# A change to a kernel

A Trainium2 kernel in raw Bass. Each change is traced through the code before it is run; then its result is given, and at the end why.

## The inputs

The reference program's inputs, by name, type and shape:

~~~text
x: float32 [2, 48, 48, 512]
L0_conv_W_qkv: float32 [512, 1536]
L0_conv_b_qkv: float32 [1536]
L0_conv_rpb: float32 [8, 13, 13]
L0_conv_W_proj: float32 [512, 512]
L0_conv_b_proj: float32 [512]
L1_conv_Wq: float32 [512, 512]
L1_conv_Wk: float32 [512, 512]
L1_conv_Wv: float32 [512, 512]
L1_conv_Wo: float32 [512, 512]
L1_conv_rel_pos_bias: float32 [95, 8]
L1_conv_particle_rel_pos_bias: float32 [31, 8]
~~~

## The kernel

This version passes the check below. Parts that the changes do not touch are left out, as marked.

~~~python
from contextlib import ExitStack
import numpy as np
import concourse.bass as bass
from concourse import mybir
F32 = mybir.dt.float32
F32R = mybir.dt.float32r
ALU = mybir.AluOpType
ACT = mybir.ActivationFunctionType
AX = mybir.AxisListType
B = 2
HW = 48
T = HW * HW
C = 512
P = 128
KC = C // P
NT = T // P
CH = 384
NCH = T // CH
EPS = 1e-5
BIG = 1e30
D0 = 32
H0 = P // D0
G0 = 2
SCALE0 = float(D0) ** -0.5
KS = 7
QR, QW = 8, 16
BR, BW = 4, 22
BAND = BR * BW
NB = HW // BR
CW = HW // QW
# ... lines 31 to 33 left out
PADR, PADC = 23, 43
OFFR, OFFC = 5, 15
TTW = 16 * 28
RUN = 15 * PADC + 28
# ... lines 38 to 43 left out
NU = HW + 3
KGW = NU * HW
NG = 2 * G0 + G1
CREDIT = 8
RING = 4
def chunks_of(keys):
# ... lines 50 to 60 stand in the diff
        _who = "a" if len(EVC) % 5 in (0, 2) else "d"
        EVC[_n, _c] = (_who, len(EVC) % 2)
        EVC_TOTAL[_who] += 1
def na_tiles():
    out = []
    for cw in range(CW):
# ... lines 67 to 79 left out
NTAB = len(NA_TABLES)
V_RING = T // (KC * BAND)
TAB_RING = 3
def build(nc, a):
    ctx = ExitStack()
    with ctx:
        def sb(name, shape, dt=F32):
            return ctx.enter_context(nc.sbuf_tensor(name, shape, dt))
        def sem(name):
            return ctx.enter_context(nc.semaphore(name))
        def overlay(*choices):
            made, largest = [], max(choices, key=lambda c: sum(int(np.prod(s[1][1:])) for s in c))
            for c in choices:
                if c is not largest:
                    with ExitStack() as scope:
                        made += [scope.enter_context(nc.sbuf_tensor(n, s, d)) for n, s, d in c]
            made += [sb(n, s, d) for n, s, d in largest]
            return {t.name: t for t in made}
        def dram(name, shape):
            return nc.dram_tensor(name, shape, F32).ap()
        res_d = dram("res_d", (P, KC, T))
        rpb_d = dram("rpb_d", (8, PADR, PADC))
# ... lines 102 to 116 stand in the diff
                     ("tab", [P, TAB_RING, 16, BW], F32)])
        KG0, TT, tmpt, tab = o["KG0"], o["TT"], o["tmpt"], o["tab"]
        KG = [KG0, KG1]
        Wg = sb("Wg", [P, KC, 3 * P])
        Wo = sb("Wo", [P, KC, C])
        Pb = sb("Pb", [P, T])
        PT = sb("PT", [P, 2, 512])
        ident = sb("ident", [P, P])
# ... lines 125 to 130 left out
        bqkv = sb("bqkv", [P, 2 * G0, 3])
# ... lines 132 to 134 left out
        mv = sb("mv", [P, KC, 2])
        gm = sb("gm", [P, KC])
        dv = sb("dv", [P, KC])
        sd = sb("sd", [P, KC])
        rstd = sb("rstd", [P, KC])
        cmax = sb("cmax", [P, 8])
# ... lines 141 to 151 stand in the diff
        s_const = sem("s_const")
        s_dram = sem("s_dram")
        s_set = sem("s_set")
        s_setp = sem("s_setp")
# ... lines 156 to 162 left out
        s_vd = sem("s_vd")
        s_bs = sem("s_bs")
        s_gp = sem("s_gp")
# ... lines 166 to 171 stand in the diff
        s_lo = sem("s_lo")
        s_vw = sem("s_vw")
        s_pv = sem("s_pv")
        s_pe = sem("s_pe")
        s_stk = [sem(f"s_stk{i}") for i in range(2)]
# ... lines 177 to 182 left out
        n_ex = sem("n_ex")
        n_tp = sem("n_tp")
        n_ev = sem("n_ev")
# ... lines 186 to 197 stand in the diff
                         "tp",
                         "eva",
                         "evd",
                         "pv",
                         "dn",
# ... lines 203 to 216 left out
        def hold(eng, semaphore, value):
            eng.wait_ge(semaphore, value)
            eng.sem_inc(s_held, 1)
# ... lines 220 to 256 left out
        def group_index(kind, b, g):
            return b * NG + g + {"na": 0, "self": G0, "causal": 2 * G0}[kind]
        def v_banks(kind):
# ... lines 260 to 265 stand in the diff
        def v_base(kind, b, g):
# ... lines 267 to 273 stand in the diff
                "na": g * (H0 // 2 * STK_NA),
                "self": g * (H0 // 2 * STK_SELF) + G0 * H0 // 2 * STK_NA,
                "causal": g * (H1 // 2 * STK_C) + G0 * H0 // 2 * (STK_NA + STK_SELF)}[kind]
        @block.sync
        def _(sp):
            def setup():
                consts = [(ident, a["ident"]), (avg, a["avg"]), (rowm, a["rowm"]), (colm, a["colm"]),
                          (bqkv, a["bqkv"]), (bproj, a["bproj"])]
                for dst, src in consts:
                    sp.dma_start(dst.ap(), src).then_inc(s_const, 16)
                sp.dma_start(YT[:, 0, 0:3 * P], a["qoh"]).then_inc(s_const, 16)
                sp.dma_start(YT[:, 1, 0:P], a["rev"]).then_inc(s_const, 16)
                sp.dma_start(YT[:, 2, 0:NU], a["tmask"]).then_inc(s_const, 16)
                n = a["relp"].shape[1]
                sp.dma_start(YT[0:8, 14, 0:n], a["relp"]).then_inc(s_const, 16)
# ... lines 289 to 330 left out
            def stack(j, slot, with_q):
                r = slice(D0 * j, D0 * j + D0)
                for i, src in enumerate((KH, KL, KH, KL)):
                    sp.dma_start(KST[D0 * i:D0 * i + D0, slot, :].bitcast(F32), src[r, :].bitcast(F32))\
                        .then_inc(s_stk[slot], 16)
                if with_q:
                    for i, src in enumerate((QH, QH, QL, QL)):
                        sp.dma_start(QS[D0 * i:D0 * i + D0, slot, :].bitcast(F32), src[r, :].bitcast(F32))\
                            .then_inc(s_stk[slot], 16)
# ... lines 340 to 342 left out
            def na(b, g):
                n0 = b * (G0 * H0 * NT) + g * (H0 * NT)
                h0 = b * (G0 * H0) + g * H0
                for j in range(H0):
                    if j >= 2:
                        hold(sp, n_sc, n0 + NT * (j - 1))
                        hold(sp, n_tab, (h0 + (j - 1)) * NTAB)
                    stack(j, j % 2, True)
                    sp.dma_start(TT[:, j % 2], tt_d[bass.ds(g * H0 + j, 1)].rearrange(
                        "o p (r c) -> p (o r) c", c=28)).then_inc(n_tt[j % 2], 16)
                stacks_end("na", b, g, H0 // 2 * STK_NA)
# ... lines 354 to 383 stand in the diff
                    for i, src in enumerate((KH, KL)):
                        sp.dma_start(KST[D1 * i:D1 * i + D1, j, :].bitcast(F32), src[r, :].bitcast(F32))\
                            .then_inc(s_stk[j], 16)
                    for i in range(2):
                        sp.dma_start(QS[D1 * i:D1 * i + D1, j, :].bitcast(F32), QH[r, :].bitcast(F32))\
                            .then_inc(s_stk[j], 16)
                stacks_end("causal", b, g, H1 // 2 * STK_C)
            def outp(b, layer):
                n0 = b * (2 * NCH * KC) + layer * NCH * KC
# ... lines 393 to 410 left out
        def _(pe):
            def mm(*args, **kw):
                return nc.tensor.matmul(*args, skip_group_check=True, **kw)
# ... lines 414 to 472 left out
            def na(b, g):
                n0 = b * (G0 * H0 * NT) + g * (H0 * NT)
                with pe.Fori(0, H0 // 2) as hp:
                    m0 = n0 + hp * (2 * NT)
                    total = 2 * NT
                    def scores(n, base=0):
                        slot, (t, cw, cls, lo, nb) = (n // NT) % 2, NA_TILES[n % NT]
                        if n % NT == 0:
                            pe.wait_ge(s_stk[slot], stk_base("na", b, g) + hp * STK_NA + STK_NA)
                        pe.wait_ge(n_ad, m0 + (CREDIT + n - RING + 1))
                        keys = KST[:, slot, :].rearrange("p (r c) -> p r c", c=HW)[
                            :, lo * BR:(lo + nb) * BR, COL0[cw]:COL0[cw] + BW]
                        bank = SC[:, (n % RING) * 512:(n % RING) * 512 + nb * BAND]
                        mm(bank, QS[:, slot, t * P:(t + 1) * P], keys, start=True, stop=True)\
                            .then_inc(n_sc, 1)
                    def pv(n):
                        t, cw, cls, lo, nb = NA_TILES[n % NT]
                        pe.wait_ge(n_ev, m0 + (n + 1))
                        pe.wait_ge(n_nr, m0 + (CREDIT + n - 1))
                        for k in range(nb):
                            last = mm(OV_NA[n % 2], PT[0:BAND, n % 2, k * P:(k + 1) * P],
                                      Vb[0:BAND, cw * NB + lo + k, :],
                                      start=(k == 0), stop=(k == nb - 1))
                        last.then_inc(n_pv, 1)
                    for n in range(2):
                        scores(n)
                    for n in range(total):
# ... lines 500 to 503 left out
                        for k in range(nb):
                            last = nc.tensor.transpose(TP[0:BAND, n % 2, k * P:(k + 1) * P],
                                                       Pb[:, (n % 4) * 512 + k * BAND:(n % 4) * 512 + (k + 1) * BAND],
                                                       ident[:, :])
                        last.then_inc(n_tp, 1)
                        if n >= 1:
                            pv(n - 1)
                    pv(total - 1)
            def transposes(chunk, slot, s, at):
                k0, w = chunk
                for k in range(0, w, P):
                    r = min(P, w - k)
# ... lines 516 to 571 stand in the diff
                tiles = [(j, i) for j in range(H1) for i in range(NT)]
                sc0 = gi * (H1 * L1_PER_HEAD)
                t0 = gi * (H1 * NT)
                ex = 0
                ev = {"a": 0, "d": 0}
                def scores(n, c):
                    j, i = tiles[n]
                    o, w = L1_CHUNKS[i][c]
                    if i == 0 and c == 0:
                        pe.wait_ge(s_stk[j], stk_base("causal", b, g) + STK_C)
                        pe.wait_ge(c_kg, gi * H1 + (j + 1))
                    r = slice(D1 * j, D1 * j + D1)
                    q = slice(i * P, (i + 1) * P)
                    bank = SC[:, o:o + w]
                    u = (HW - 1 - i * P // HW) * HW + o
                    mm(bank, QS[:, j, q], KST[:, j, o:o + w], start=True, stop=False)
                    mm(bank, QL[r, q], KH[r, o:o + w], start=False, stop=False)
                    mm(bank, qoh[:, i % 3, :], KG[j][:, u:u + w], start=False, stop=True)\
                        .then_inc(s["sc"], 1)
                def pv(n, c):
                    j, i = tiles[n]
                    if c == 0 :
                        pe.wait_ge(s["nr"], t0 + (n + CREDIT))
                    who, slot = EVC[n, c]
                    ev[who] += 1
                    pe.wait_ge(s["ev" + who], gi * EVC_TOTAL[who] + ev[who])
                    o, w = L1_CHUNKS[i][c]
                    for k in range(0, w, P):
                        rows = min(P, w - k)
                        end = o + k + rows == causal_keys(i)
                        last = mm(OV[:, 0:P], PT[0:rows, slot, k:k + P], V[0:rows, (o + k) // P, :], start=(o + k == 0), stop=end)
                    if end:
                        last.then_inc(s["pv"], 1)
# ... lines 605 to 607 left out
                for n, (j, i) in enumerate(tiles):
                    here = len(L1_CHUNKS[i])
                    ahead = len(L1_CHUNKS[tiles[n + 1][1]]) if n + 1 < len(tiles) else 0
                    for c in range(max(here, ahead)):
                        if c < here:
                            ex += 1
                            pe.wait_ge(s["ex"], sc0 + ex)
# ... lines 615 to 621 left out
                pv(*behind)
            def outp(b, layer):
                n0 = b * (2 * NCH) + layer * NCH
                pe.wait_ge(s_wo, b * 32 + 16 * (layer + 1))
                for c in range(NCH):
                    for t in range(3):
# ... lines 628 to 636 stand in the diff
                products(b, layer, NCH - 1)
            def products(b, layer, c):
                n0 = b * (2 * NCH) + layer * NCH
                pe.wait_ge(s_oy, n0 * 3 + 3 * (c + 1))
                for m in range(KC):
                    n = c * KC + m
                    if n >= 4:
                        pe.wait_ge(s_oa, n0 * KC + (CREDIT + n - 3))
                    for k in range(KC):
                        last = mm(SC[:, (n % 4) * 512:(n % 4) * 512 + CH], Wo[:, k, m * P:(m + 1) * P],
                                  yT[:, c % 2, k, :], start=(k == 0), stop=(k == KC - 1))
                    last.then_inc(s_om, 1)
            def final(b):
                for t in range(NT):
                    if t >= 2:
                        pe.wait_ge(s_fe, b * NT + (t - 1))
                    for k in range(KC):
                        last = nc.tensor.transpose(TP[:, t % 2, k * P:(k + 1) * P],
                                                   XN[:, k, t * P:(t + 1) * P], ident[:, :])
                    last.then_inc(s_ft, 1)
            run_phases(pe, setup, load, norm, proj, na, selfa, causal, outp, final)
        @block.scalar
        def _(act):
            def setup():
                act.sem_inc(s_xe, CREDIT)
# ... lines 662 to 667 stand in the diff
            def load(b):
                for t in range(0, NT, 2):
                    act.wait_ge(s_xt, b * NT + (t + 1))
                    if t:
                        act.wait_ge(s_xe, b * NT + (CREDIT + t))
                    nc.scalar.activation(XN[:, :, t * P:(t + 1) * P],
                                         TP[:, t % 2, :].rearrange("p (k n) -> p k n", k=KC),
                                         ACT.Copy).then_inc(s_xe, 1)
            def norm(b, layer):
                d0 = b * 2 + layer
                act.wait_ge(s_st, d0 * 6 + 5)
                nc.scalar.activation(sd[:, :], dv[:, :], ACT.Sqrt, bias=epst[:, 0:1]).then_inc(s_sq, 1)
            def proj(kind, b, g):
                gi = group_index(kind, b, g)
                for n in range(2 * NCH):
                    c, m = n // 2, 1 - n % 2
                    act.wait_ge(s_pq, gi * (2 * NCH) + (n + 1))
                    src = SC[:, (n % 3) * 512:(n % 3) * 512 + CH]
                    dst = (QH, KH)[m][:, c * CH:(c + 1) * CH]
# ... lines 687 to 690 left out
                    bias = bsel[:, m:m + 1]
                    if n == 0:
                        nc.scalar.activation(bsel[:, :], bqkv[:, bass.ds(g + row, 1), :].rearrange(
                            "p o n -> p (o n)"), ACT.Copy).then_inc(s_bs, 1)
                        act.wait_ge(s_bs, (b * (2 * G0) + g + (row + 1)))
                    if kind == "na" and m == 0:
                        dst = dst.rearrange("p (w r c) -> p w r c", w=CW, c=QW)
                        src = src.rearrange("p (r w c) -> p w r c", w=CW, c=QW)
                    nc.scalar.activation(dst, src, ACT.Identity, bias=bias).then_inc(s_hi, 1)
                v0 = v_base(kind, b, g)
                for n, (t0, w) in enumerate(v_banks(kind)):
                    if n % 2:
                        continue
# ... lines 704 to 713 stand in the diff
                    m0 = n0 + hp * (2 * NT)
                    def copy(n):
                        nb = NA_TILES[n % NT][4]
                        act.wait_ge(n_tp, m0 + (n + 1))
                        nc.scalar.activation(PT[0:BAND, n % 2, 0:nb * P], TP[0:BAND, n % 2, 0:nb * P],
                                             ACT.Copy).then_inc(n_ev, 1)
                    for n in range(2 * NT):
                        w = NA_TILES[n % NT][4] * BAND
                        act.wait_ge(n_nm, m0 + (n + 1))
                        p = Pb[:, (n % 4) * 512:(n % 4) * 512 + w]
                        nc.scalar.activation(p, p, ACT.Exp, bias=nmax[:, n % RING:n % RING + 1],
                                             accum_out=rsum[:, n % RING, 0:1]).then_inc(n_ex, 1)
                        if n:
# ... lines 727 to 752 stand in the diff
                tp0 = gi * (H1 * L1_PER_HEAD)
                t0 = gi * (H1 * NT)
                tp = 0
                pending = None
                def copy(n, c, count):
                    who, slot = EVC[n, c]
                    if who == "a":
                        w = -(-L1_CHUNKS[n % NT][c][1] // P) * P
                        act.wait_ge(s["tp"], tp0 + count)
                        nc.scalar.activation(PT[:, slot, 0:w], TP[:, slot, 0:w], ACT.Copy)\
                            .then_inc(s["eva"], 1)
                for n in range(H1 * NT):
                    i = n % NT
                    act.wait_ge(s["nm"], t0 + (n + 1))
                    act.wait_ge(s["dn"], t0 + (n + CREDIT - 1))
                    for c, (o, w) in enumerate(L1_CHUNKS[i]):
                        nc.scalar.activation(Pb[:, o:o + w], SC[:, o:o + w], ACT.Exp,
                                             bias=nmax[:, n % 2:n % 2 + 1],
                                             accum_out=rsum[:, n % 2, c:c + 1]).then_inc(s["ex"], 1)
# ... lines 772 to 775 left out
            def outp(b, layer):
                n0 = b * (2 * NCH) + layer * NCH
                for c in range(NCH):
                    for t in range(3):
                        n = 3 * c + t
                        act.wait_ge(s_op, n0 * 3 + (n + 1))
                        if t == 0 and c >= 2:
                            act.wait_ge(s_om, n0 * KC + KC * (c - 1))
# ... lines 784 to 796 stand in the diff
            def final(b):
                for t in range(0, NT, 2):
                    act.wait_ge(s_ft, b * NT + (t + 1))
                    if t:
                        act.wait_ge(s_fe, b * NT + t)
                    nc.scalar.activation(YT[:, t, :], TP[:, t % 2, :], ACT.Copy).then_inc(s_fe, 1)
            run_phases(act, setup, load, norm, proj, na, selfa, causal, outp, final)
        @block.vector
        def _(dve):
# ... lines 806 to 870 left out
            def proj(kind, b, g):
                gi = group_index(kind, b, g)
                for n in range(2 * NCH):
# ... lines 874 to 878 left out
                    if kind == "na" and m == 0:
                        src = src.rearrange("p (r w c) -> p w r c", w=CW, c=QW)
                        hi = hi.rearrange("p (w r c) -> p w r c", w=CW, c=QW)
                        lo = lo.rearrange("p (w r c) -> p w r c", w=CW, c=QW)
                    if kind == "causal":
                        ins = nc.vector.tensor_tensor(lo, src, hi.bitcast(F32), ALU.subtract)
                    else:
                        parts = [(lo, src, hi)] if kind != "na" or m else [
                            (lo[:, w], src[:, w], hi[:, w]) for w in range(CW)]
                        for lo_, src_, hi_ in parts:
                            ins = nc.vector.scalar_tensor_tensor(
                                out=lo_, in0=src_, scalar=bsel[:, m:m + 1], in1=hi_.bitcast(F32),
                                op0=ALU.add, op1=ALU.subtract)
                    ins.then_inc(s_lo, 1)
                v0 = v_base(kind, b, g)
                for n, (t0, w) in enumerate(v_banks(kind)):
                    if n % 2 == 0:
# ... lines 896 to 905 stand in the diff
                    m0 = n0 + hp * (2 * NT)
                    k0 = (b * (G0 * H0) + g * H0 + hp * 2) * NTAB
                    def norm_out(n):
                        e, t = n % RING, NA_TILES[n % NT][0]
                        dve.wait_ge(n_pv, m0 + (n + 1))
# ... lines 911 to 917 stand in the diff
                        tb = (n // NT) * NTAB + NA_TABLE_OF[n % NT]
                        if n >= 3:
                            norm_out(n - 3)
                        dve.wait_ge(n_sc, m0 + (n + 1))
                        hold(dve, n_tab, k0 + (tb + 1))
                        w = nb * BAND
                        nc.vector.tensor_tensor_reduce(
# ... lines 925 to 927 left out
                            op0=ALU.add, op1=ALU.max, accum_out=cmax[:, n % 2:n % 2 + 1]).then_inc(n_ad, 1)
                        dve.wait_ge(n_ad, m0 + (CREDIT + n + 1))
                        nc.vector.tensor_scalar(nmax[:, n % RING:n % RING + 1], cmax[:, n % 2:n % 2 + 1], -1.0, None,
                                                ALU.mult).then_inc(n_nm, 1)
                    for n in range(2 * NT - 3, 2 * NT):
                        norm_out(n)
            def negate_max(s, e, chunks, count):
                dve.wait_ge(s["cm"], count)
                nc.vector.tensor_reduce(nmax[:, e:e + 1], cmax[:, 0:chunks], AX.X, ALU.max, negate=True)\
                    .then_inc(s["nm"], 1)
            def finish(s, e, chunks, count, exps, mine, out):
                dve.wait_ge(s["ex"], exps)
                nc.vector.tensor_reduce(den[:, e:e + 1], rsum[:, e, 0:chunks], AX.X, ALU.add)\
                    .then_inc(s["dn"], 1)
                dve.wait_ge(s["dn"], count + CREDIT)
                nc.vector.reciprocal(rden[:, e:e + 1], den[:, e:e + 1]).then_inc(s["rd"], 1)
                dve.wait_ge(s["rd"], count)
                dve.wait_ge(s["pv"], count)
# ... lines 946 to 991 stand in the diff
                sc0 = gi * (H1 * L1_PER_HEAD)
                t0 = gi * (H1 * NT)
                for j in range(H1):
                    ps = PS[:, bass.ds(g * H1 + j, 1), :].to_broadcast([P, NU, HW])
                    ts = TS[:, bass.ds(g * H1 + j, 1), :].rearrange("p o u -> p u o").to_broadcast([P, NU, HW])
                    nc.vector.tensor_tensor(KG[j].ap().rearrange("p (u n) -> p u n", n=HW), ps, ts, ALU.add)\
                        .then_inc(c_kg, 1)
                sc = [0]
                def chunk_max(n, c):
                    o, w = L1_CHUNKS[n % NT][c]
                    sc[0] += 1
                    dve.wait_ge(s["sc"], sc0 + sc[0])
                    nc.vector.tensor_reduce(cmax[:, c:c + 1], SC[:, o:o + w], AX.X, ALU.max)\
                        .then_inc(s["cm"], 1)
                def out_of(n):
                    i, j = n % NT, n // NT
                    exps = j * L1_PER_HEAD + sum(len(L1_CHUNKS[x]) for x in range(i + 1))
                    finish(s, n % 2, len(L1_CHUNKS[i]), t0 + (n + 1), sc0 + exps, slice(j * D1, (j + 1) * D1),
                           YT[:, i, bass.ds(g * P + j * D1, D1)])
# ... lines 1011 to 1023 left out
                                nc.vector.tensor_copy(PT[:, slot, 0:w], TP[:, slot, 0:w]).then_inc(s["evd"], 1)
# ... lines 1025 to 1031 left out
            def outp(b, layer):
                n0 = b * (2 * NCH * KC) + layer * NCH * KC
                for c in range(NCH):
                    for m in range(KC):
# ... lines 1036 to 1039 left out
                        src = SC[:, (n % 4) * 512:(n % 4) * 512 + CH].rearrange("p (r c) -> p r c", c=HW)
# ... lines 1041 to 1044 left out
                        else:
                            nc.vector.tensor_tensor(dst, src, add, ALU.add).then_inc(s_oa, 1)
            def final(b):
                for t in range(1, NT, 2):
                    dve.wait_ge(s_ft, b * NT + (t + 1))
                    dve.wait_ge(s_fe, b * NT + t)
                    nc.vector.tensor_copy(YT[:, t, :], TP[:, t % 2, :]).then_inc(s_fe, 1)
            run_phases(dve, setup, load, norm, proj, na, selfa, causal, outp, final)
        @block.gpsimd
        def _(pool):
            def proj(kind, b, g):
                gi = group_index(kind, b, g)
                hold(pool, s_w, gi * 16 + 16)
# ... lines 1058 to 1063 stand in the diff
                        if t >= V_RING:
                            hold(pool, s_pv, v0 + ((t - V_RING) // 4 + 1))
                        cw, rb = t // NB, t % NB
                        grid = XN.ap().rearrange("p k (r c) -> p k r c", c=HW)
# ... lines 1068 to 1070 left out
            def na(b, g):
                h0 = b * (G0 * H0) + g * H0
                n0 = b * (G0 * H0 * NT) + g * (H0 * NT)
                for j in range(H0):
                    hold(pool, n_tt[j % 2], (b * G0 + g) * (H0 // 2 * 16) + (j // 2 + 1) * 16)
                    for x, (cw, cls, nb, n) in enumerate(NA_TABLES):
# ... lines 1077 to 1079 left out
                        nr = nb * BR
# ... lines 1081 to 1113 left out
        first = min(max(q - KS // 2, 0), HW - KS)
# ... lines 1115 to 1117 left out
        for cls, (q0, w0) in enumerate(((0, 0), (QR, QR - BR), (HW - QR, HW - QR - BR))):
# ... lines 1119 to 1135 left out
    bqkv = arr["L0_conv_b_qkv"].reshape(2, 3, 2, P).transpose(3, 0, 2, 1).reshape(P, 2 * G0, 3)
# ... lines 1137 to 1147 left out
~~~

## The check

Each version is built for the chip and then run in the instruction-level simulator with its race detector on. The run must end, and the outputs must be finite and agree with the reference within bounds. A version can fail by a data race, a semaphore race, a deadlock, NaN or inf, wrong values, a read of memory that it has not written, or a refusal by the build. The simulator fills memory that was never written with NaN and refuses most reads of bytes that still belong to an earlier tile.

## Change 1, to the kernel above

~~~diff
--- before.py
+++ after.py
@@ -50,11 +50,16 @@
     return [(c, min(512, keys - c)) for c in range(0, keys, 512)]
 SELF_CHUNKS = chunks_of(T)
 NC0 = len(SELF_CHUNKS)
+UT = CH // P
+UNITS = H0 * T // CH
+NM = UT * NC0
+PAIRS = NT // 2
+M_AT = [range(0, 3)] + [range(2 * p + 1, 2 * p + 3) for p in range(1, 7)] + [range(0)] * 2
+MT_AT = {3: 0, 6: 1, 8: 2}
 def causal_keys(i):
     return ((P * (i + 1) - 1) // HW + 1) * HW
 L1_CHUNKS = [chunks_of(causal_keys(i)) for i in range(NT)]
 L1_PER_HEAD = sum(len(c) for c in L1_CHUNKS)
-EVA0 = (0, 2)
 EVC, EVC_TOTAL = {}, {"a": 0, "d": 0}
 for _n in range(H1 * NT):
     for _c in range(len(L1_CHUNKS[_n % NT])):
@@ -102,15 +107,19 @@
         tt_d = dram("tt_d", (8, P, TTW))
         part_d = dram("part_d", (8, 2 * HW - 1))
         XN = sb("XN", [P, KC, T])
-        YT = sb("YT", [P, NT, C])
+        o = overlay([("YT", [P, NT, C], F32)],
+                    [("YA", [P, NT, G0 * P], F32), ("YC", [P, G0, T], F32)])
+        YT, YA, YC = o["YT"], o["YA"], o["YC"]
         QH, QL = sb("QH", [P, T], F32R), sb("QL", [P, T], F32R)
         KH, KL = sb("KH", [P, T], F32R), sb("KL", [P, T], F32R)
         o = overlay([("KST", [P, 2, T], F32R), ("QS", [P, 2, T], F32R)],
                     [("yT", [P, 2, KC, CH], F32)])
         KST, QS, yT = o["KST"], o["QS"], o["yT"]
         o = overlay([("Vb", [P, CW * NB, P], F32)],
+                    [("VX", [P, NT, H0, 2 * D0], F32)],
                     [("V", [P, NT, P], F32), ("KG1", [P, KGW], F32R)],
                     [("res", [P, 2, CH], F32)])
+        VX = o["VX"]
         Vb, V, KG1, res = o["Vb"], o["V"], o["KG1"], o["res"]
         o = overlay([("KG0", [P, KGW], F32R)],
                     [("TT", [P, 2, 16, 28], F32), ("tmpt", [P, 16, 28], F32),
@@ -141,11 +150,17 @@
         nmax = sb("nmax", [P, RING])
         rsum = sb("rsum", [P, RING, 8])
         den = sb("den", [P, 2])
+        um = sb("um", [P, 2])
+        MM = sb("MM", [P, 2, D0], F32R)
+        rec = sb("rec", [D0, CH])
         rden = sb("rden", [P, RING])
         bsel = sb("bsel", [P, 3])
         SC = ctx.enter_context(nc.psum_tensor("SC", [P, 5 * 512], F32))
         TP = ctx.enter_context(nc.psum_tensor("TP", [P, 2, 512], F32))
         OV = ctx.enter_context(nc.psum_tensor("OV", [P, 512], F32))
+        ST = SC[:, 0:4 * 512].rearrange("p (s k n) -> p s k n", s=2, k=2)
+        AM = [SC[:, 4 * 512:5 * 512], TP[:, 0, :]]
+        MT = TP[0:D0, 1, :]
         OV_NA = [OV[:, 0:P], SC[:, 4 * 512:4 * 512 + P]]
         s_bar = sem("s_bar")
         s_held = sem("s_held")
@@ -166,6 +181,7 @@
         s_sq = sem("s_sq")
         s_w = sem("s_w")
         s_ws = sem("s_ws")
+        s_one = sem("s_one")
         s_wo = sem("s_wo")
         s_pq = sem("s_pq")
         s_hi = sem("s_hi")
@@ -186,12 +202,23 @@
         n_pv = sem("n_pv")
         n_rd = sem("n_rd")
         n_nr = sem("n_nr")
+        f_q = [sem(f"f_q{i}") for i in range(3)]
+        f_am = sem("f_am")
+        f_cm = sem("f_cm")
+        f_um = sem("f_um")
+        f_mh = sem("f_mh")
+        f_ml = sem("f_ml")
+        f_mt = sem("f_mt")
+        f_mr = sem("f_mr")
+        f_st = sem("f_st")
+        f_ex = sem("f_ex")
+        f_pv = sem("f_pv")
+        f_rd = sem("f_rd")
+        f_nr = sem("f_nr")
         dense = {}
-        for k in "fc":
+        for k in "c":
             dense[k] = {n: sem(f"{k}_{n}") for n in
-                        ("q0",
-                         "q1",
-                         "sc",
+                        ("sc",
                          "cm",
                          "nm",
                          "ex",
@@ -260,6 +287,12 @@
             n = CW * NB if kind == "na" else NT
             return [(t, min(4, n - t)) for t in range(0, n, 4)]
         V_IMG = G0 * len(v_banks("na")) + (G0 + G1) * len(v_banks("self"))
+        def v_copy(kind, n, t0, w):
+            src = SC[:, (3 + n % 2) * 512:(3 + n % 2) * 512 + w * P]
+            if kind == "self":
+                return VX[:, t0:t0 + w, :, 0:D0], src.rearrange("p (t h n) -> p t h n", h=H0, n=D0)
+            src = src.rearrange("p (t n) -> p t n", n=P)
+            return (Vb[0:BAND, t0:t0 + w, :], src[0:BAND]) if kind == "na" else (V[:, t0:t0 + w, :], src)
         def band_tokens(t):
             return Pb[:, (t % V_RING) * KC * BAND:(t % V_RING + 1) * KC * BAND].rearrange(
                 "p (k n) -> p k n", k=KC)
@@ -267,7 +300,7 @@
             per = len(v_banks(kind))
             return b * V_IMG + g * per + {"na": 0, "self": G0 * len(v_banks("na")),
                                           "causal": G0 * (len(v_banks("na")) + per)}[kind]
-        STK_NA, STK_SELF, STK_C = 8 * 16, 4 * 16, 4 * 16
+        STK_NA, STK_SELF, STK_C = 8 * 16, 3 * 16, 4 * 16
         STK_IMG = G0 * H0 // 2 * (STK_NA + STK_SELF) + G1 * H1 // 2 * STK_C
         def stk_base(kind, b, g):
             return b * STK_IMG + {
@@ -354,30 +387,30 @@
                 for slot in range(2):
                     hold(sp, n_tt[slot], (b * G0 + g + 1) * (H0 // 2 * 16))
             def selfa(b, g):
-                s = dense["f"]
-                t0 = (b * G0 + g) * (H0 * NT)
-                def queries(j, i, waits=True):
-                    r = slice(D0 * j, D0 * j + D0)
-                    for e in range(2):
-                        if waits:
-                            hold(sp, s["sc"], (t0 + i * 2 + (NT * j + e - 1)) * NC0)
-                        for k, src in enumerate((QH, QH, QL, QL)):
-                            sp.dma_start(QS[D0 * k:D0 * k + D0, 0, e * P:(e + 1) * P].bitcast(F32),
-                                         src[r, bass.ds(i * 2 * P + e * P, P)].bitcast(F32))\
-                                .then_inc(s[f"q{e}"], 16)
-                queries(0, 0, waits=False)
-                stack(0, 0, False)
-                for j in range(H0):
-                    if j:
-                        queries(j, 0)
-                    queries(j, 1)
-                    if j + 1 < H0:
-                        stack(j + 1, (j + 1) % 2, False)
-                    with sp.Fori(2, NT // 2) as i:
-                        queries(j, i)
+                u0 = (b * G0 + g) * UNITS
+                def keys(j):
+                    for i, src in enumerate((KH, KL, KH)):
+                        sp.dma_start(KST[D0 * i:D0 * i + D0, j % 2, :].bitcast(F32),
+                                     src[D0 * j:D0 * j + D0, :].bitcast(F32)).then_inc(s_stk[j % 2], 16)
+                def queries(u):
+                    j, c, slot = u // NCH, u % NCH, u % 3
+                    for i, src in enumerate((QH, QH, QL)):
+                        sp.dma_start(QS[D0 * i:D0 * i + D0, 0, slot * CH:(slot + 1) * CH].bitcast(F32),
+                                     src[D0 * j:D0 * j + D0, c * CH:(c + 1) * CH].bitcast(F32))\
+                            .then_inc(f_q[slot], 16)
+                queries(0)
+                keys(0)
+                queries(1)
+                queries(2)
+                keys(1)
+                for u in range(3, UNITS):
+                    hold(sp, f_st, (u0 + (u - 2)) * PAIRS)
+                    queries(u)
+                    if u % NCH == 2 and u // NCH + 1 < H0:
+                        keys(u // NCH + 1)
                 stacks_end("self", b, g, H0 // 2 * STK_SELF)
-                for e in range(2):
-                    hold(sp, s[f"q{e}"], (t0 + H0 * NT) * 32)
+                for slot in range(3):
+                    hold(sp, f_q[slot], (b * G0 + g + 1) * (UNITS // 3 * 48))
             def causal(b, g):
                 for j in range(H1):
                     r = slice(D1 * j, D1 * j + D1)
@@ -516,56 +549,63 @@
                     last = nc.tensor.transpose(TP[0:r, slot, k:k + P], Pb[:, k0 + k:k0 + k + r], ident[:, :])
                 last.then_inc(s["tp"], 1)
             def selfa(b, g):
-                s = dense["f"]
-                t0 = (b * G0 + g) * (H0 * NT)
-                k0 = stk_base("self", b, g)
-                def scores(t, head, e, c):
-                    if c == 0:
-                        pe.wait_ge(s[f"q{e}"], (t0 + t - e) * 32 + 64)
-                        for slot in range(2):
-                            pe.wait_ge(s_stk[slot], k0 + (head + 1 + (1 - slot)) // 2 * STK_SELF)
-                    o, w = SELF_CHUNKS[c]
-                    ins = mm(SC[:, o:o + w], QS[:, 0, e * P:(e + 1) * P], KST.ap().rearrange(
-                        "p s t -> p (s t)")[:, bass.ds((head % 2) * T + o, w)], start=True, stop=True)
-                    ins.then_inc(s["sc"], 1)
-                def pv(t, head, e, c, n_a, n_d):
-                    if c == 0:
-                        pe.wait_ge(s["nr"], t0 + t + CREDIT)
-                    if c in EVA0:
-                        pe.wait_ge(s["eva"], n_a)
-                    else:
-                        pe.wait_ge(s["evd"], n_d)
-                    o, w = SELF_CHUNKS[c]
-                    for k in range(0, w, P):
-                        last = mm(OV[:, 0:P], PT[:, (e * NC0 + c) % 2, k:k + P], V[:, (o + k) // P, :],
-                                  start=(o + k == 0), stop=(o + k == T - P))
-                    if c == NC0 - 1:
-                        last.then_inc(s["pv"], 1)
-                def counts(t, c):
-                    na_ = sum(1 for x in EVA0 if x <= c)
-                    return (t0 + t) * len(EVA0) + na_, (t0 + t) * (NC0 - len(EVA0)) + (c + 1 - na_)
-                def pair(i, first, last):
-                    for e in range(2):
-                        t = i * 2 + e
-                        head = t // NT
-                        for c in range(NC0):
-                            pe.wait_ge(s["ex"], (t0 + t) * NC0 + (c + 1))
-                            transposes(SELF_CHUNKS[c], (e * NC0 + c) % 2, s, None)
-                            if not (last and e == 1):
-                                scores(t + 1, (t + 1) // NT, 1 - e, c)
-                            if c > 0:
-                                pv(t, head, e, c - 1, *counts(t, c - 1))
-                            elif not (first and e == 0):
-                                pv(t - 1, (t - 1) // NT, 1 - e, NC0 - 1, *counts(t - 1, NC0 - 1))
-                pairs = H0 * NT // 2
-                for c in range(NC0):
-                    scores(0, 0, 0, c)
-                pair(0, True, False)
-                with pe.Fori(1, pairs - 1) as i:
-                    pair(i, False, False)
-                pair(pairs - 1, False, True)
-                t = H0 * NT - 1
-                pv(t, H0 - 1, 1, NC0 - 1, *counts(t, NC0 - 1))
+                gi = b * G0 + g
+                u0 = gi * UNITS
+                def maximum(u, n):
+                    slot, j = u % 3, u // NCH
+                    if n == 0:
+                        pe.wait_ge(f_q[slot], gi * (UNITS // 3 * 48) + (u // 3 + 1) * 48)
+                        if u % NCH == 0:
+                            pe.wait_ge(s_stk[j % 2], stk_base("self", b, g) + (j // 2 + 1) * STK_SELF)
+                    pe.wait_ge(f_cm, (u0 + u) * NM + (CREDIT + n - 1))
+                    i, (o, w) = n // NC0, SELF_CHUNKS[n % NC0]
+                    q0 = slot * CH + i * P
+                    mm(AM[(u * NM + n) % 2][:, 0:w], QS[0:3 * D0, 0, q0:q0 + P],
+                       KST[0:3 * D0, j % 2, o:o + w], start=True, stop=True).then_inc(f_am, 1)
+                def rows(u, i):
+                    pe.wait_ge(f_ml, (u0 + u) * UT + (i + 1))
+                    pe.wait_ge(f_mr, (u0 + u) * UT + (CREDIT + i))
+                    nc.tensor.transpose(MT[:, i * P:(i + 1) * P], MM[:, (u * UT + i) % 2, :].bitcast(F32),
+                                        ident[:, :]).then_inc(f_mt, 1)
+                def scores(u, p):
+                    slot, j = u % 3, u // NCH
+                    n = u * PAIRS + p
+                    if p == 0:
+                        pe.wait_ge(f_mr, (u0 + u) * UT + (CREDIT + UT))
+                    pe.wait_ge(f_ex, u0 * PAIRS + (CREDIT + n - 1))
+                    for k in range(2):
+                        t = 2 * p + k
+                        last = mm(ST[:, n % 2, k, 0:CH], KST[:, j % 2, t * P:(t + 1) * P],
+                                  QS[:, 0, slot * CH:(slot + 1) * CH], start=True, stop=True)
+                    last.then_inc(f_st, 1)
+                def pv(u, p):
+                    n = u * PAIRS + p
+                    pe.wait_ge(f_ex, u0 * PAIRS + (CREDIT + n + 1))
+                    if p == 0:
+                        pe.wait_ge(f_nr, u0 + (CREDIT + u))
+                    for k in range(2):
+                        t = 2 * p + k
+                        last = mm(OV[0:2 * D0, 0:CH], VX[:, t, u // NCH, :],
+                                  Pb[:, (n % 3) * 2 * CH + k * CH:(n % 3) * 2 * CH + (k + 1) * CH],
+                                  start=(t == 0), stop=(t == NT - 1))
+                    last.then_inc(f_pv, 1)
+                for n in range(NM):
+                    maximum(0, n)
+                for i in range(UT):
+                    rows(0, i)
+                for u in range(UNITS):
+                    for p in range(PAIRS):
+                        scores(u, p)
+                        if u + 1 < UNITS:
+                            for n in M_AT[p]:
+                                maximum(u + 1, n)
+                            if p in MT_AT:
+                                rows(u + 1, MT_AT[p])
+                        if p:
+                            pv(u, p - 1)
+                        elif u:
+                            pv(u - 1, PAIRS - 1)
+                pv(UNITS - 1, PAIRS - 1)
             def causal(b, g):
                 s = dense["c"]
                 gi = b * G1 + g
@@ -628,9 +668,10 @@
                         n = 3 * c + t
                         if n >= 2:
                             pe.wait_ge(s_oy, n0 * 3 + (n - 1))
-                        for k in range(KC):
+                        for k in range(KC if layer else G0):
                             last = nc.tensor.transpose(TP[:, n % 2, k * P:(k + 1) * P],
-                                                       YT[:, n, k * P:(k + 1) * P], ident[:, :])
+                                                       (YT if layer else YA)[:, n, k * P:(k + 1) * P],
+                                                       ident[:, :])
                         last.then_inc(s_op, 1)
                     if c > 0:
                         products(b, layer, c - 1)
@@ -662,6 +703,8 @@
                 for s in dense.values():
                     act.sem_inc(s["nr"], CREDIT)
                     act.sem_inc(s["dn"], CREDIT)
+                for s in (f_cm, f_mt, f_mr, f_ex, f_pv, f_nr):
+                    act.sem_inc(s, CREDIT)
                 act.sem_inc(n_ad, CREDIT)
                 act.sem_inc(n_nr, CREDIT)
                 act.sem_inc(s_oa, CREDIT)
@@ -704,10 +747,7 @@
                     act.wait_ge(s_pv, v0 + (n + 1))
                     if n:
                         act.wait_ge(s_pe, v0 + n)
-                    rows, dst = (BAND, Vb) if kind == "na" else (P, V)
-                    nc.scalar.activation(dst[0:rows, t0:t0 + w, :], SC[0:rows, (3 + n % 2) * 512:
-                                         (3 + n % 2) * 512 + w * P].rearrange("p (t n) -> p t n", n=P),
-                                         ACT.Copy).then_inc(s_pe, 1)
+                    nc.scalar.activation(*v_copy(kind, n, t0, w), ACT.Copy).then_inc(s_pe, 1)
             def na(b, g):
                 n0 = b * (G0 * H0 * NT) + g * (H0 * NT)
                 with act.Fori(0, H0 // 2) as hp:
@@ -727,26 +767,13 @@
                             copy(n - 1)
                     copy(2 * NT - 1)
             def selfa(b, g):
-                s = dense["f"]
-                t0 = (b * G0 + g) * (H0 * NT)
-                with act.Fori(0, H0 * NT // 2) as i:
-                    for e in range(2):
-                        t = t0 + i * 2 + e
-                        act.wait_ge(s["nm"], t + 1)
-                        act.wait_ge(s["dn"], t + (CREDIT - 1))
-                        for c in range(NC0 + 1):
-                            if c < NC0:
-                                o, w = SELF_CHUNKS[c]
-                                nc.scalar.activation(Pb[:, o:o + w], SC[:, o:o + w], ACT.Exp,
-                                                     bias=nmax[:, e:e + 1],
-                                                     accum_out=rsum[:, e, c:c + 1]).then_inc(s["ex"], 1)
-                            k = c - 1
-                            if k in EVA0:
-                                act.wait_ge(s["tp"], t * NC0 + (k + 1))
-                                o, w = SELF_CHUNKS[k]
-                                sl = (e * NC0 + k) % 2
-                                nc.scalar.activation(PT[:, sl, 0:w], TP[:, sl, 0:w], ACT.Copy)\
-                                    .then_inc(s["eva"], 1)
+                n0 = (b * G0 + g) * (UNITS * PAIRS)
+                for n in range(UNITS * PAIRS):
+                    act.wait_ge(f_st, n0 + (n + 1))
+                    act.wait_ge(f_pv, n0 + (CREDIT + n - 2))
+                    nc.scalar.activation(
+                        Pb[:, (n % 3) * 2 * CH:(n % 3 + 1) * 2 * CH].rearrange("p (k n) -> p k n", k=2),
+                        ST[:, n % 2, :, 0:CH], ACT.Exp).then_inc(f_ex, 1)
             def causal(b, g):
                 s = dense["c"]
                 gi = b * G1 + g
@@ -784,13 +811,14 @@
                         src = TP[:, n % 2, :].rearrange("p (k n) -> p k n", k=KC)
                         dst = yT[:, c % 2, :, t * P:(t + 1) * P]
                         if layer == 0:
-                            for k in range(KC):
-                                if k < G0:
-                                    d_ = yT[:, c % 2, k, :].rearrange("p (r w c) -> p w r c", w=CW, c=QW)[:, t]
-                                    s_ = src[:, k, :].rearrange("p (r c) -> p r c", c=QW)
-                                else:
-                                    d_, s_ = dst[:, k, :], src[:, k, :]
+                            for k in range(G0):
+                                d_ = yT[:, c % 2, k, :].rearrange("p (r w c) -> p w r c", w=CW, c=QW)[:, t]
+                                s_ = src[:, k, :].rearrange("p (r c) -> p r c", c=QW)
                                 ins = nc.scalar.activation(d_, s_, ACT.Identity, bias=bqkv[:, k, 2:3])
+                            if t < G0:
+                                k = G0 + t
+                                ins = nc.scalar.activation(yT[:, c % 2, k, :], YC[:, t, c * CH:(c + 1) * CH],
+                                                           ACT.Identity, bias=bqkv[:, k, 2:3])
                             ins.then_inc(s_oy, 1)
                         else:
                             nc.scalar.activation(dst, src, ACT.Copy).then_inc(s_oy, 1)
@@ -896,10 +924,7 @@
                         continue
                     dve.wait_ge(s_pv, v0 + (n + 1))
                     dve.wait_ge(s_pe, v0 + n)
-                    rows, dst = (BAND, Vb) if kind == "na" else (P, V)
-                    nc.vector.tensor_copy(dst[0:rows, t0:t0 + w, :], SC[0:rows, (3 + n % 2) * 512:
-                                          (3 + n % 2) * 512 + w * P].rearrange("p (t n) -> p t n", n=P))\
-                        .then_inc(s_pe, 1)
+                    nc.vector.tensor_copy(*v_copy(kind, n, t0, w)).then_inc(s_pe, 1)
             def na(b, g):
                 n0 = b * (G0 * H0 * NT) + g * (H0 * NT)
                 with dve.Fori(0, H0 // 2) as hp:
@@ -911,7 +936,7 @@
                         nc.vector.reciprocal(rden[:, e:e + 1], rsum[:, e, 0:1]).then_inc(n_rd, 1)
                         dve.wait_ge(n_rd, m0 + (n + 1))
                         nc.vector.tensor_scalar(
-                            YT[:, t, bass.ds(g * P + hp * (2 * D0) + (n // NT) * D0, D0)],
+                            YA[:, t, bass.ds(g * P + hp * (2 * D0) + (n // NT) * D0, D0)],
                             OV_NA[n % 2][:, bass.ds(hp * (2 * D0) + (n // NT) * D0, D0)], rden[:, e:e + 1], None, ALU.mult).then_inc(n_nr, 1)
                     for n in range(2 * NT):
                         t, cw, cls, lo, nb = NA_TILES[n % NT]
@@ -946,46 +971,53 @@
                 nc.vector.tensor_scalar(out, OV[:, mine], rden[:, e:e + 1], None, ALU.mult)\
                     .then_inc(s["nr"], 1)
             def selfa(b, g):
-                s = dense["f"]
-                t0 = (b * G0 + g) * (H0 * NT)
-                def chunk_max(t, c):
-                    o, w = SELF_CHUNKS[c]
-                    dve.wait_ge(s["sc"], (t0 + t) * NC0 + (c + 1))
-                    nc.vector.tensor_reduce(cmax[:, c:c + 1], SC[:, o:o + w], AX.X, ALU.max)\
-                        .then_inc(s["cm"], 1)
-                def copy(t, e, c):
-                    if c in EVA0:
+                gi = b * G0 + g
+                u0 = gi * UNITS
+                nc.vector.memset(MM.ap().bitcast(F32), 0.0)
+                def maximum(u, n):
+                    i, (o, w) = n // NC0, SELF_CHUNKS[n % NC0]
+                    dve.wait_ge(f_am, (u0 + u) * NM + (n + 1))
+                    nc.vector.tensor_reduce(cmax[:, n % NC0:n % NC0 + 1], AM[(u * NM + n) % 2][:, 0:w],
+                                            AX.X, ALU.max).then_inc(f_cm, 1)
+                    if n % NC0 < NC0 - 1:
                         return
-                    o, w = SELF_CHUNKS[c]
-                    sl = (e * NC0 + c) % 2
-                    dve.wait_ge(s["tp"], (t0 + t) * NC0 + (c + 1))
-                    nc.vector.tensor_copy(PT[:, sl, 0:w], TP[:, sl, 0:w]).then_inc(s["evd"], 1)
-                def out_of(t, e):
-                    head = t // NT
-                    finish(s, e, NC0, t0 + t + 1, (t0 + t) * NC0 + NC0, bass.ds(head * D0, D0),
-                           YT[:, bass.ds(t % NT, 1), bass.ds(head * D0 + g * P + G0 * P, D0)].rearrange(
-                               "p o c -> p (o c)"))
-                def pair(i, first, last):
-                    for e in range(2):
-                        t = i * 2 + e
-                        ahead = not (last and e == 1)
-                        for c in range(NC0):
-                            copy(t, e, c)
-                            if ahead:
-                                chunk_max(t + 1, c)
-                            if c == 0 and not (first and e == 0):
-                                out_of(t - 1, 1 - e)
-                        if ahead:
-                            negate_max(s, 1 - e, NC0, (t0 + t) * NC0 + 2 * NC0)
-                for c in range(NC0):
-                    chunk_max(0, c)
-                negate_max(s, 0, NC0, t0 * NC0 + NC0)
-                pairs = H0 * NT // 2
-                pair(0, True, False)
-                with dve.Fori(1, pairs - 1) as i:
-                    pair(i, False, False)
-                pair(pairs - 1, False, True)
-                out_of(H0 * NT - 1, 1)
+                    e, t = (u * UT + i) % 2, (u0 + u) * UT + (i + 1)
+                    dve.wait_ge(f_cm, (u0 + u) * NM + (CREDIT + n + 1))
+                    nc.vector.tensor_reduce(um[:, e:e + 1], cmax[:, 0:NC0], AX.X, ALU.max, negate=True)\
+                        .then_inc(f_um, 1)
+                    dve.wait_ge(f_um, t)
+                    dve.wait_ge(f_mt, t + (CREDIT - 2))
+                    nc.vector.tensor_copy(MM[:, e, 0:1], um[:, e:e + 1]).then_inc(f_mh, 1)
+                    dve.wait_ge(f_mh, t)
+                    nc.vector.tensor_tensor(MM[:, e, 1:2], um[:, e:e + 1], MM[:, e, 0:1].bitcast(F32),
+                                            ALU.subtract).then_inc(f_ml, 1)
+                def rows(u, i):
+                    q0 = (u % 3) * CH + i * P
+                    dve.wait_ge(f_mt, (u0 + u) * UT + (CREDIT + i + 1))
+                    nc.vector.tensor_copy(QS[3 * D0:4 * D0, 0, q0:q0 + P], MT[:, i * P:(i + 1) * P])\
+                        .then_inc(f_mr, 1)
+                def out_of(u):
+                    j, c = u // NCH, u % NCH
+                    dve.wait_ge(f_pv, (u0 + u) * PAIRS + (CREDIT + PAIRS))
+                    nc.vector.reciprocal(rec[:, :], OV[D0:2 * D0, 0:CH]).then_inc(f_rd, 1)
+                    dve.wait_ge(f_rd, u0 + (u + 1))
+                    nc.vector.tensor_tensor(
+                        YC[D0 * j:D0 * j + D0, bass.ds(g, 1), c * CH:(c + 1) * CH].rearrange("p o n -> p (o n)"),
+                        OV[0:D0, 0:CH], rec[:, :], ALU.mult).then_inc(f_nr, 1)
+                for n in range(NM):
+                    maximum(0, n)
+                for i in range(UT):
+                    rows(0, i)
+                for u in range(UNITS):
+                    for p in range(PAIRS):
+                        if u + 1 < UNITS:
+                            for n in M_AT[p]:
+                                maximum(u + 1, n)
+                            if p in MT_AT:
+                                rows(u + 1, MT_AT[p])
+                        if p == 0 and u:
+                            out_of(u - 1)
+                out_of(UNITS - 1)
             def causal(b, g):
                 s = dense["c"]
                 gi = b * G1 + g
@@ -1058,6 +1090,13 @@
                 q = Wg[:, :, 0:P]
                 scale = SCALE1 if kind == "causal" else SCALE0
                 nc.gpsimd.tensor_scalar(q, q, scale, None, ALU.mult).then_inc(s_ws, 1)
+                if kind == "self":
+                    o0 = (b * G0 + g) * 3
+                    hold(pool, s_ws, gi + 1)
+                    nc.gpsimd.memset(VX[:, :, :, D0:2 * D0], 1.0).then_inc(s_one, 1)
+                    for slot in range(2):
+                        hold(pool, s_one, o0 + (slot + 1))
+                        nc.gpsimd.memset(KST[3 * D0:4 * D0, slot, :].bitcast(F32), 1.0).then_inc(s_one, 1)
                 if kind == "na":
                     v0 = v_base(kind, b, g)
                     for t in range(CW * NB):
~~~

### Trace

1. Hunks in order.
   - Constants: UT=3, UNITS=24, NM=15, PAIRS=9, M_AT, MT_AT. EVA0 goes.
   - Overlays: YA and YC beside YT, VX beside V and Vb.
   - Small tiles um, MM, rec. PSUM views ST (SC banks 0-3), AM (SC bank 4, TP bank 0), MT (TP bank 1).
   - Semaphores s_one and f_*. Dense "f" goes.
   - v_copy. STK_SELF = 48.
   - Sync `selfa`: three-row key stacks, query slots u%3.
   - PE `selfa`: maximum, rows, scores, pv. PE `outp` reads YA in layer 0.
   - ACT: credits, v_copy, Exp into Pb, `outp` from YC.
   - DVE: v_copy, YA in `na`, new `selfa`.
   - Pool: ones into VX and KST rows 96-127.

2. Space. YA is 18·256 = 4608 words and YC 2·2304 = 4608, together 9216, equal to YT. On a tie `max` returns the first choice, YT, and `c is not largest` scopes the other. VX is 18·4·64 = 4608 words, below V+KG1 = 2304+2448 = 4752. Growth is um 2 + MM 64 + rec 384 = 450 words, 1800 bytes. The visible large tiles come to about 51100 words of the roughly 53248 usable ones; several tiles are in omitted lines, so the total cannot be formed. A small risk stays.

3. Schedule. SELF_CHUNKS has 5 chunks. M_AT gives n = 0-2, 3-4, 5-6, 7-8, 9-10, 11-12, 13-14: all 15. `rows` 0, 1, 2 at p = 3, 6, 8 need n = 4, 9, 14, issued at p = 1, 4, 6. Closed.

4. Can AM be overwritten early? Maximum n waits `f_cm` ≥ 15(u0+u)+8+n-1, so n-1 reductions are done and bank n-2 is free. Group length 360 is even, so parity carries over. The DVE waits `f_am` for n+1. Closed.

5. Prologue deadlock? `maximum(0,14)` on DVE has t=3 and waits `f_mt` ≥ 9, one transpose. PE's maximum 14 needs only 13 reductions, so PE reaches `rows(0,0)`, which needs `f_ml` ≥ 1 and `f_mr` ≥ 8 (credit). It raises f_mt to 9. `rows(0,1)` waits f_mr ≥ 9, given by DVE `rows(0,0)` after maximum 14. No cycle. MM slot t-3 is free at f_mt ≥ t-2, which is exactly the wait.

6. Steady state, u=5, p=0. PE issues scores(5,0), maxima 0-2 of unit 6, then pv(4,8). DVE does the three maxima, then out_of(4), waiting f_pv = 5·9+8. From the DVE, PE's maxima need only reductions placed before out_of. At p=1, maximum 4 needs three reductions, already placed; then pv(5,0) waits f_nr ≥ 8+5, given by out_of(4). Last unit: out_of(23) waits 216+8, met by the trailing pv(23,8). Closed.

7. ST and Pb. Scores n waits f_ex ≥ 8+n-1, freeing slot n-2. Exp n waits f_st n+1 and f_pv ≥ 8+n-2, so pv n-3 has released Pb slot n%3. 216 divides by 2 and 3, so groups join. Pb's 2304 words are 3·768. Each matmul writes 384 words in one bank. Closed.

8. Bank sharing. MT's three columns share TP bank 1; `rows(u,i)` waits f_mr ≥ 3(u0+u)+8+i, so no DVE read is open there. OV: pv(u,0) follows f_nr. ACT's ST read and PE's next write use different bank pairs. Closed.

9. QS and KST. queries(u) holds f_st ≥ 9(u0+u-2), so unit u-3 has finished scoring and, earlier on PE, its maxima. The Trainium skill says matmuls start and complete in program order, so f_st covers them. f_q steps by 48 and the next 48 are issued only after that release, so no wait is met by mixed DMAs. keys(2) goes at u=8 after units 0-5; keys(3) at u=14 after 0-11. Waits of base+48 and base+96 match. PE wants keys(2) in unit 11, already queued. Closed.

10. Are QS rows 96-127 written before scores? MM is memset to zero, then columns 0 and 1 take high and low parts of the negated maximum. The transpose gives [32,128], copied to partitions 96-127; scores waits f_mr ≥ 3(u0+u)+8+3. Rows 98-127 are zero against ones in KST, so nothing unwritten enters. The DVE overwrite of slot (u+1)%3 follows f_mt from a transpose issued after all scores of u-2. Closed.

11. The memset has no semaphore. DVE is strict FIFO as the Trainium skill (TensorE page) states; the later f_cm, f_um and f_mh waits are on newer DVE instructions, and PE's f_ml wait is too. At the second group the final f_mt was waited for in DVE `rows`. RAW pairs cmax→um, um→MM, MM high→low and rec→multiply each carry a wait. rec's WAR at the last unit is closed by f_pv, since pv(23,0) needed f_nr.

12. Pool ones. Holds order s_ws → VX → slot 0 → slot 1, but the third s_one increment, for KST slot 1, is awaited by nobody before PE reads it. Is it published? It rests on the phase boundary, whose lines are omitted. Boundaries likely already publish compute writes. The same boundary must keep the memsets behind the former phase's KST and V readers. Plausible, not proven for the Pool. VX columns 32-63 are disjoint from v_copy's 0-31.

13. Arithmetic. The 128-row product is KH·QH + KL·QH + KH·QL − max, so Exp stays near or below 1. OV rows 0-31 hold values and 32-63 sums. YC at partitions 32j, block g, natural token order, matches the old column g·P+G0·P+32j; `self` queries are not permuted. The dropped KL·QL term is second order. A negation sign error? `negate=True` gives −max, and it is added. Correct.

14. `outp` layer 0. PE transposes two blocks; ACT reads two. At t=0 and 1 it copies YC blocks 0 and 1 into yT blocks 2 and 3 for chunk c; at t=2 `ins` is the last of the k loop. One s_oy per t, and products waits 3(c+1). Writes for c ≥ 2 follow the s_om wait at t=0. Closed.

15. Legality. DVE reads one PSUM operand per instruction; um and MM both start in quadrant 0; reciprocal moves 32 partitions from 32 to 0; Pool touches SBUF only. Semaphores: 15 removed, 16 added. Dense "c" no longer carries q0 and q1, and causal names neither.

16. Weighing. No certain fault was found. Riskiest is the unawaited slot 1 memset (B), resting on the omitted boundary; next is space (H). The riskiest new operand, QS rows 96-127, closes with the f_mr wait in `scores`. The forecast is a pass.

Verdict before the run: it passes the check (chance of passing: 77 in 100).

### Result

The version passed the check.

## Why change 1 passed

A near version failed with a data race:

~~~text
RaceCondition: Serialization hazard (Pool instruction with Q7 core 6 writing SBUF partitions 96-111 then Pool instruction with Q7 core 0 writing SBUF partitions 96-111): the earlier instruction is Pool instruction #226 and engine Pool is only synchronized with Pool instructions through #224 when the current instruction issues; two Q7 cores both reading, or both writing, the same 16 SBUF partitions at the same time can corrupt data and hang the Pool engine (seen on trn2 hardware). Make the Pool engine wait for the earlier instruction's completion before it issues the current one.
Earlier instruction:
[cut]
~~~

From that version to this one:

~~~diff
--- before.py
+++ after.py
@@ -182,4 +182,5 @@
         s_w = sem("s_w")
         s_ws = sem("s_ws")
+        s_one = sem("s_one")
         s_wo = sem("s_wo")
         s_pq = sem("s_pq")
@@ -703,5 +704,5 @@
                     act.sem_inc(s["nr"], CREDIT)
                     act.sem_inc(s["dn"], CREDIT)
-                for s in (f_cm, f_mr, f_ex, f_pv, f_nr):
+                for s in (f_cm, f_mt, f_mr, f_ex, f_pv, f_nr):
                     act.sem_inc(s, CREDIT)
                 act.sem_inc(n_ad, CREDIT)
@@ -986,4 +987,5 @@
                         .then_inc(f_um, 1)
                     dve.wait_ge(f_um, t)
+                    dve.wait_ge(f_mt, t + (CREDIT - 2))
                     nc.vector.tensor_copy(MM[:, e, 0:1], um[:, e:e + 1]).then_inc(f_mh, 1)
                     dve.wait_ge(f_mh, t)
@@ -992,5 +994,5 @@
                 def rows(u, i):
                     q0 = (u % 3) * CH + i * P
-                    dve.wait_ge(f_mt, (u0 + u) * UT + (i + 1))
+                    dve.wait_ge(f_mt, (u0 + u) * UT + (CREDIT + i + 1))
                     nc.vector.tensor_copy(QS[3 * D0:4 * D0, 0, q0:q0 + P], MT[:, i * P:(i + 1) * P])\
                         .then_inc(f_mr, 1)
@@ -1090,7 +1092,10 @@
                 nc.gpsimd.tensor_scalar(q, q, scale, None, ALU.mult).then_inc(s_ws, 1)
                 if kind == "self":
-                    nc.gpsimd.memset(VX[:, :, :, D0:2 * D0], 1.0)
+                    o0 = (b * G0 + g) * 3
+                    hold(pool, s_ws, gi + 1)
+                    nc.gpsimd.memset(VX[:, :, :, D0:2 * D0], 1.0).then_inc(s_one, 1)
                     for slot in range(2):
-                        nc.gpsimd.memset(KST[3 * D0:4 * D0, slot, :].bitcast(F32), 1.0)
+                        hold(pool, s_one, o0 + (slot + 1))
+                        nc.gpsimd.memset(KST[3 * D0:4 * D0, slot, :].bitcast(F32), 1.0).then_inc(s_one, 1)
                 if kind == "na":
                     v0 = v_base(kind, b, g)
~~~

The easiest place to break is the Pool block in `proj` for `kind == "self"`. `memset(VX[:, :, :, D0:2 * D0], 1.0)` starts at partition 0, so Q7 core 6 writes partitions 96-111. `memset(KST[3 * D0:4 * D0, slot, :]...)` starts at 96, and cores are counted from the operand's start, so core 0 writes 96-111. Different addresses do not help: the rule in the message concerns two cores writing the same 16 partitions at once. The Trainium skill's GPSIMD page adds that consecutive Pool instructions are no barrier between cores.

The near version issued these memsets with no increments and no holds. Its message, core 6 then core 0 on 96-111, fits the `VX` memset followed by the slot 0 `KST` memset. That pair is likely, since the message gives only #226 and synchronization through #224. The scaling of `Wg` also starts at partition 0, so it needs completion before the `KST` writes too.

Here `hold(pool, s_ws, gi + 1)` waits for the scaling. The `VX` memset raises `s_one`, and `hold(pool, s_one, o0 + (slot + 1))` requires o0+1 before slot 0 and o0+2 before slot 1. Three increments per group match `o0 = (b * G0 + g) * 3`.

The trace in hindsight. The forecast was right. Step 12 decided it only in part: it recorded the order `s_ws`, `VX`, slot 0, slot 1, but asked who reads the ones afterwards and not which Q7 cores share partitions 96-111, the hazard those holds prevent.

The recount agrees at 15 maxima, 216 pairs, 360 maxima per group, 450 words of growth and 16 added semaphores.

Step 2 lacked the full space total, step 12 guessed at the omitted phase boundary, and the 15 removed semaphores in step 15 lean partly on omitted names. The result settles that the build had room and that the checker accepts the unawaited third `s_one` increment. It settles nothing about the chip.

To carry over. When Pool instructions with different start partitions follow each other, count the Q7 cores from each operand's start and check that the Pool engine waits for the earlier one's completion wherever two different cores write the same 16 partitions, even in different tensors.
